# A change to a kernel

A Trainium2 kernel in Tile for eight cores. Each change is traced through the code before it is run; then its result is given, and at the end why.

## The reference

~~~python
import numpy as np
import jax
import jax.numpy as jnp
def _softmax(x, axis=-1):
    return jax.nn.softmax(x, axis=axis)
def _gelu(x):
    return jax.nn.gelu(x, approximate=True)
def _silu(x):
    return jax.nn.silu(x)
def _sigmoid(x):
    return jax.nn.sigmoid(x)
def _layernorm(x, axis=-1, eps=1e-05):
    m = jnp.mean(x, axis=axis, keepdims=True)
    v = jnp.var(x, axis=axis, keepdims=True)
    return (x - m) / jnp.sqrt(v + eps)
def _scatter_add(tgt, idx, src, axis=0):
    return tgt.at[idx].add(src)
def _segment_sum(src, seg, n):
    return jax.ops.segment_sum(src, seg, n)
kernel_name = 'mk_sandwich_d1_jaxref_r8_51b853'
def setup_float32(seed: int=0):
    np.random.seed(seed)
    _w = jnp.asarray
    def _L0_attn_setup():
        import jax, jax.numpy as jnp
        import numpy as np
        import math
        D_MODEL = 128
        NUM_HEADS = 16
        D_HEAD = D_MODEL // NUM_HEADS
        BATCH = 4
        SEQ = 256
        def _trunc_normal(key, shape, sd):
            return sd * jax.random.truncated_normal(key, -3.0, 3.0, shape, dtype=jnp.float32)
        key = jax.random.key(0)
        kx, kq, kk, kv, ko = jax.random.split(key, 5)
        sd = (2.0 / (NUM_HEADS * D_HEAD + D_MODEL)) ** 0.5
        x = jax.random.normal(kx, (BATCH, SEQ, D_MODEL), dtype=jnp.float32)
        WQ = _trunc_normal(kq, (NUM_HEADS, D_HEAD, D_MODEL), sd)
        WK = _trunc_normal(kk, (NUM_HEADS, D_HEAD, D_MODEL), sd)
        WV = _trunc_normal(kv, (NUM_HEADS, D_HEAD, D_MODEL), sd)
        WO = _trunc_normal(ko, (NUM_HEADS, D_MODEL, D_HEAD), sd)
        return {'x': x, 'WQ': WQ, 'WK': WK, 'WV': WV, 'WO': WO}
    _L0_attn_in = _L0_attn_setup()
    def _L0_ffn_setup():
        import jax, jax.numpy as jnp
        import numpy as np
        E, D, F = (8, 128, 512)
        B, S = (4, 256)
        def _layernorm(x, g, b, eps=1e-05):
            mu = jnp.mean(x, axis=-1, keepdims=True)
            var = jnp.var(x, axis=-1, keepdims=True)
            return (x - mu) * jax.lax.rsqrt(var + eps) * g + b
        key = jax.random.key(0)
        ks = jax.random.split(key, 5)
        return {'input_features': jax.random.normal(ks[0], (B, S, D), jnp.float32), 'centroids': jax.random.normal(ks[1], (E, D), jnp.float32) * 0.1, 'ln_g': jnp.ones((E, D), jnp.float32), 'ln_b': jnp.zeros((E, D), jnp.float32), 'w1': jax.random.normal(ks[2], (E, F, D), jnp.float32) * (1.0 / np.sqrt(D).astype(np.float32)), 'b1': jnp.zeros((E, F), jnp.float32), 'w2': jax.random.normal(ks[3], (E, D, F), jnp.float32) * (1.0 / np.sqrt(F).astype(np.float32)), 'b2': jnp.zeros((E, D), jnp.float32)}
    _L0_ffn_in = _L0_ffn_setup()
    _d = {'L0_attn_x': _L0_attn_in['x'], 'L0_attn_WQ': _L0_attn_in['WQ'], 'L0_attn_WK': _L0_attn_in['WK'], 'L0_attn_WV': _L0_attn_in['WV'], 'L0_attn_WO': _L0_attn_in['WO'], 'L0_ffn_centroids': _L0_ffn_in['centroids'], 'L0_ffn_ln_g': _L0_ffn_in['ln_g'], 'L0_ffn_ln_b': _L0_ffn_in['ln_b'], 'L0_ffn_w1': _L0_ffn_in['w1'], 'L0_ffn_b1': _L0_ffn_in['b1'], 'L0_ffn_w2': _L0_ffn_in['w2'], 'L0_ffn_b2': _L0_ffn_in['b2']}
    _x0 = _d['L0_attn_x']
    _d['L0_attn_x'] = jax.random.normal(jax.random.fold_in(jax.random.key(0), 1), (16, 256, 128), dtype=_x0.dtype)
    del _x0
    return _d
def reference_float32(L0_attn_x, L0_attn_WQ, L0_attn_WK, L0_attn_WV, L0_attn_WO, L0_ffn_centroids, L0_ffn_ln_g, L0_ffn_ln_b, L0_ffn_w1, L0_ffn_b1, L0_ffn_w2, L0_ffn_b2):
    def _L0_attn_ref(x, WQ, WK, WV, WO):
        import jax, jax.numpy as jnp
        import numpy as np
        import math
        D_MODEL = 128
        NUM_HEADS = 16
        D_HEAD = D_MODEL // NUM_HEADS
        BATCH = 4
        SEQ = 256
        def _trunc_normal(key, shape, sd):
            return sd * jax.random.truncated_normal(key, -3.0, 3.0, shape, dtype=jnp.float32)
        Q = jnp.einsum('bsd,hkd->bhsk', x, WQ)
        K = jnp.einsum('bsd,hkd->bhsk', x, WK)
        V = jnp.einsum('bsd,hkd->bhsk', x, WV)
        d_k = Q.shape[-1]
        scores = jnp.einsum('bhqd,bhkd->bhqk', Q, K) / math.sqrt(d_k)
        seq_len = x.shape[-2]
        causal = jnp.tril(jnp.ones((seq_len, seq_len), dtype=bool))
        scores = jnp.where(causal, scores, -jnp.inf)
        probs = jax.nn.softmax(scores, axis=-1)
        attn = jnp.einsum('bhqk,bhkv->bhqv', probs, V)
        return jnp.einsum('bhsv,hdv->bsd', attn, WO)
    def _L0_ffn_ref(input_features, centroids, ln_g, ln_b, w1, b1, w2, b2):
        import jax, jax.numpy as jnp
        import numpy as np
        E, D, F = (8, 128, 512)
        B, S = (4, 256)
        def _layernorm(x, g, b, eps=1e-05):
            mu = jnp.mean(x, axis=-1, keepdims=True)
            var = jnp.var(x, axis=-1, keepdims=True)
            return (x - mu) * jax.lax.rsqrt(var + eps) * g + b
        Bf, Sf, Df = input_features.shape
        x = input_features.reshape(-1, Df)
        aff = x @ centroids.T
        assign = jnp.argmax(aff, axis=1)
        order = jnp.argsort(assign)
        xs = x[order]
        es = assign[order]
        alpha = jax.nn.sigmoid(jnp.take_along_axis(aff[order], es[:, None], axis=1))
        nE = centroids.shape[0]
        y = jnp.zeros_like(xs)
        for e in range(nE):
            h = _layernorm(xs, ln_g[e], ln_b[e])
            h = jax.nn.relu(h @ w1[e].T + b1[e])
            ye = xs + h @ w2[e].T + b2[e]
            y = y + jnp.where((es == e)[:, None], ye, 0.0)
        out_sorted = alpha * y + (1.0 - alpha) * xs
        inv = jnp.argsort(order)
        return out_sorted[inv].reshape(Bf, Sf, Df)
    x = L0_attn_x
    x = x + _layernorm(_L0_attn_ref(_layernorm(x, axis=-1), L0_attn_WQ, L0_attn_WK, L0_attn_WV, L0_attn_WO), axis=-1)
    x = x + _layernorm(_L0_ffn_ref(_layernorm(x, axis=-1), L0_ffn_centroids, L0_ffn_ln_g, L0_ffn_ln_b, L0_ffn_w1, L0_ffn_b1, L0_ffn_w2, L0_ffn_b2), axis=-1)
    return x
_drawn_inputs = setup_float32
def setup_float32(seed=0):
    import zlib
    import numpy as np
    out = dict(_drawn_inputs(seed))
    spreads = {'L0_ffn_ln_g': (1.0, 0.2),
     'L0_ffn_ln_b': (0.0, 0.368),
     'L0_ffn_b1': (0.0, 0.375),
     'L0_ffn_b2': (0.0, 0.271)}
    factors = {}
    for name, (base, spread) in spreads.items():
        noise = np.random.default_rng([zlib.crc32(name.encode()), seed]).standard_normal(out[name].shape)
        drawn = base * np.exp(spread * noise) if base else spread * noise
        out[name] = jnp.asarray(drawn.astype(out[name].dtype))
    for name, factor in factors.items():
        out[name] = (out[name] * factor).astype(out[name].dtype)
    return out
def setup_inputs():
    return {k: jnp.asarray(v).astype(jnp.bfloat16) for k, v in setup_float32(0).items()}
def reference(**inputs):
    out = reference_float32(**{k: v.astype(jnp.float32) for k, v in inputs.items()})
    return jax.tree.map(lambda v: v.astype(jnp.bfloat16), out)
~~~

## The kernel

This version passes the check below.

~~~python
import numpy as np
from contextlib import ExitStack
import concourse.bass as bass
import concourse.tile as tile
from concourse import mybir
F32 = mybir.dt.float32
F16 = mybir.dt.float16
BF16 = mybir.dt.bfloat16
U16 = mybir.dt.uint16
ALU = mybir.AluOpType
ACTF = mybir.ActivationFunctionType
AX = mybir.AxisListType
EPS = 1e-5
GROUPS = [list(range(8))]
def input_shard_spec():
    c = ("core_a", "core_b", "hbm")
    return {
        "L0_attn_x": (c, None, None),
        "L0_ffn_w1": (c, None, None),
        "L0_ffn_w2": (c, None, None),
        "L0_ffn_ln_g": (c, None),
        "L0_ffn_ln_b": (c, None),
        "L0_ffn_b1": (c, None),
    }
def _bf16_bits(a):
    return (np.ascontiguousarray(a, dtype=np.float32).view(np.uint32) >> 16).astype(np.uint16)
def _consts():
    eye = np.eye(128, dtype=np.float32)
    cen = eye - 1.0 / 128.0
    sel = eye.copy()
    sel[127, :] = -1.0
    e127 = np.zeros((128, 128), np.float32)
    e127[0, 127] = 1.0
    small = np.zeros((128, 32), np.float32)
    for p in range(128):
        small[p, 16 + (p // 8) % 4] = 1.0
        small[p, 20 + p // 32] = 1.0
    small[:, 4] = EPS
    small[:, 5] = EPS * EPS
    small[:, 6] = 1.0
    small[:, 8:16] = 128.0 * (7 - np.arange(8))[None, :] + np.arange(128)[:, None]
    return np.concatenate(
        [eye.astype(np.float16).view(np.uint16), _bf16_bits(eye), _bf16_bits(cen), _bf16_bits(sel), _bf16_bits(e127),
         small.view(np.uint16)], axis=1)
def _slots():
    row = (128 * (7 - np.arange(8))[:, None] + np.arange(128)[None, :]).astype(np.float16).reshape(1, 1024)
    return np.repeat(row, 128, axis=0).view(np.uint16)
def kernel(tc, ins, outs):
    nc = tc.nc
    V, S, P, T, SY = nc.vector, nc.scalar, nc.gpsimd, nc.tensor, nc.sync
    x_in = ins["L0_attn_x"]
    out = outs[0]
    E = mybir.EngineType
    with ExitStack() as st:
        cp = st.enter_context(tc.sbuf_pool(name="cp", bufs=1))
        wk = st.enter_context(tc.sbuf_pool(name="wk", bufs=2))
        pp = st.enter_context(tc.sbuf_pool(name="pp", bufs=4))
        ps = st.enter_context(tc.psum_pool(name="ps", bufs=2))
        p1 = st.enter_context(tc.psum_pool(name="p1", bufs=1))
        st.enter_context(tc.manual_schedule())
        st_b = st.enter_context(ExitStack())
        pb = st_b.enter_context(tc.psum_pool(name="pb", bufs=2))
        def ct(shape, dt, name):
            return cp.tile(shape, dt, name=name)
        S.preload_act_table_set("natural_log_exp_and_others")
        cst = ct([128, 704], U16, "cst")
        xs = ct([128, 4, 128], BF16, "xs")
        wqkv = ct([128, 3, 128], BF16, "wqkv")
        xr = ct([128, 4, 128], BF16, "xr")
        w1e = ct([128, 4, 128], BF16, "w1e")
        w2e = ct([128, 4, 128], BF16, "w2e")
        wo = ct([128, 16, 8], BF16, "wo")
        gb = ct([128, 2], BF16, "gb")
        b1p = ct([128, 512], BF16, "b1p")
        b2t = ct([8, 128], BF16, "b2t")
        b2c = ct([128, 128], F16, "b2c")
        cenT = ct([128, 8], BF16, "cenT")
        SY.dma_start(out=xs[:, 0:2, :], in_=x_in[0].rearrange("(t p) d -> p t d", p=128))
        S.dma_start(out=cst[:], in_=nc.inline_tensor(_consts(), name="cst_table")[:, :])
        SY.dma_start(out=wqkv[:, 1, :], in_=ins["L0_attn_WK"].rearrange("h k d -> (h k) d"))
        S.dma_start(out=wqkv[:, 0, :], in_=ins["L0_attn_WQ"].rearrange("h k d -> (h k) d"))
        SY.dma_start(out=wqkv[:, 2, :], in_=ins["L0_attn_WV"].rearrange("h k d -> (h k) d"))
        SY.dma_start(out=xs[:, 2:4, :], in_=x_in[1].rearrange("(t p) d -> p t d", p=128))
        SY.dma_start(out=w1e[:], in_=ins["L0_ffn_w1"][0].rearrange("(c p) d -> p c d", p=128))
        SY.dma_start(out=gb[:, 0:1], in_=ins["L0_ffn_ln_g"].rearrange("a d -> d a"))
        SY.dma_start(out=gb[:, 1:2], in_=ins["L0_ffn_ln_b"].rearrange("a d -> d a"))
        warm = ct([128, 256], F16, "warm")
        P.memset(warm[:], 0.0)
        bank_a = p1.tile([128, 288], F32, name="bank_a")
        bank_b = p1.tile([128, 288], F32, name="bank_b")
        as_pv = lambda t: t[:].rearrange("p (t h k) -> p t h k", t=2, h=16)
        as_acc = lambda t: t[:, 0:256].rearrange("p (t d) -> p t d", t=2)
        def busy(n, w=256, bank=None):
            for _ in range(n):
                T.matmul((bank or bank_a)[:, 0:w], warm[:, 0:128], warm[:, 0:w], start=True, stop=True,
                         skip_group_check=True)
        busy(14)
        P.memset(b1p[:], 0.0)
        SY.dma_start(out=w2e[:], in_=ins["L0_ffn_w2"][0].rearrange("d (c f) -> d c f", c=4))
        SY.dma_start(out=b1p[0:1, :], in_=ins["L0_ffn_b1"][:, :])
        SY.dma_start(out=wo[:], in_=ins["L0_attn_WO"].rearrange("h d k -> d h k"))
        SY.dma_start(out=cenT[:], in_=ins["L0_ffn_centroids"].rearrange("e d -> d e"))
        slots = ct([128, 1024], U16, "slots")
        for b in range(2):
            SY.dma_start(out=xr[:, 2 * b:2 * b + 2, :], in_=x_in[b].rearrange("(p i) d -> p i d", i=2))
        SY.dma_start(out=slots[:], in_=nc.inline_tensor(_slots(), name="slot_table")[:, :])
        SY.dma_start(out=b2t[:], in_=ins["L0_ffn_b2"][:, :])
        ident = cst[:, 0:128].bitcast(F16)
        identb = cst[:, 128:256].bitcast(BF16)
        cmat = cst[:, 256:384].bitcast(BF16)
        sel = cst[:, 384:512].bitcast(BF16)
        e127 = cst[:, 512:640].bitcast(BF16)
        small = cst[:, 640:704].bitcast(F32)
        eps, eps2 = small[:, 4:5], small[:, 5:6]
        Va = ct([128, 4, 16, 9], F16, "Va")
        P.memset(Va[:, :, :, 8:9], 1.0)
        am = ct([128, 4, 128], F16, "am")
        P.memset(am[:], 0.0)
        P.memset(b2c[:], 0.0)
        xa = ct([128, 4, 128], F16, "xa")
        P.memset(xa[:, :, 127:128], 1.0)
        ones = ct([128, 1], BF16, "ones")
        P.memset(ones[:], 1.0)
        mv = ct([128, 4, 2], F32, "mv")
        st1 = ct([128, 4, 6], F32, "st1")
        rs1 = ct([128, 4], F32, "rs1")
        xnT = ct([128, 4, 128], F16, "xnT")
        Qm = ct([128, 4, 512], F16, "Qm")
        q16 = ct([128, 512], F16, "q16")
        Km = ct([128, 4, 512], F16, "Km")
        k16 = ct([128, 512], F16, "k16")
        wT = ct([128, 3, 128], F16, "wT")
        xf = xnT[:].rearrange("p t q -> p (t q)")
        def ln_stats(b):
            for t in (2 * b, 2 * b + 1):
                V.bn_stats(st1[:, t, :], xs[:, t, :])
            for t in (2 * b, 2 * b + 1):
                V.bn_aggr(mv[:, t, :], st1[:, t, :])
        def ln_rstd(b):
            ln = wk.tile([128, 2], F32, name="ln1")
            S.activation(ln[:], mv[:, 2 * b:2 * b + 2, 1], ACTF.Ln, bias=eps)
            S.activation(rs1[:, 2 * b:2 * b + 2], ln[:], ACTF.Exp, scale=-0.5)
        def ln_apply(b):
            pt = ps.tile([128, 2, 128], F16, name="ps")
            for i, t in enumerate((2 * b, 2 * b + 1)):
                xn = wk.tile([128, 128], F16, name="xn")
                V.tensor_scalar(xn[:], xs[:, t, :], mv[:, t, 0:1], rs1[:, t:t + 1], ALU.subtract, ALU.mult)
                T.transpose(pt[:, i, :], xn[:], ident)
            V.tensor_copy(xnT[:, 2 * b:2 * b + 2, :], pt[:])
        def sl(b):
            return slice(256 * b, 256 * b + 256)
        def scores(b, u):
            sc = pb.tile([128, 2, 512], F32, name="big")
            q0 = 256 * b
            for ii in range(2):
                j, i = u // 2, 2 * (u % 2) + ii
                T.matmul(sc[:, ii, 0:256], Km[:, j, q0:q0 + 128], Qm[:, i, q0:q0 + 256], start=True, stop=True)
                T.matmul(sc[:, ii, 256:384], Km[:, j, q0 + 128:q0 + 256], Qm[:, i, q0 + 128:q0 + 256], start=True, stop=True)
            return sc
        def exps(sc):
            pt = pp.tile([128, 2, 3, 128], BF16, name="pt")
            S.activation(pt[:].rearrange("p a c q -> p a (c q)"), sc[:, :, 0:384], ACTF.Exp, scale=float(8 ** -0.5))
            P.affine_select(out=pt[:, :, 0::2, :], in_=pt[:, :, 0::2, :], compare_op=ALU.is_ge, fill=0.0, base=0,
                            pattern=[[0, 2], [0, 2], [1, 128]], channel_multiplier=-1)
            return pt
        def pvmm(b, u, pv, pt):
            for ii in range(2):
                h = 4 * (2 * (u % 2) + ii) + u // 2
                T.matmul(pv[:, 1, h, :], pt[:, ii, 1, :], Va[:, 2 * b, h, :], start=True, stop=False)
                T.matmul(pv[:, 1, h, :], pt[:, ii, 2, :], Va[:, 2 * b + 1, h, :], start=False, stop=True)
                T.matmul(pv[:, 0, h, :], pt[:, ii, 0, :], Va[:, 2 * b, h, :], start=True, stop=True)
        woc = ct([128, 136], F16, "woc")
        xc = ct([128, 4, 8], F32, "xc")
        okay = ct([128, 4, 32], BF16, "okay")
        x1 = ct([128, 4, 128], F32, "x1")
        h16 = ct([128, 4, 128], F16, "h16")
        xm = ct([128, 8, 4, 128], F16, "xm")
        amT = ct([128, 4, 128], F16, "amT")
        yout = ct([128, 4, 128], BF16, "yout")
        wall = ct([128, 8, 1024], F16, "wall")
        def stages(V, S, P, T, wk, pp, ps, pz):
            def attention_safe(b, pv):
                q0 = 256 * b
                for h in range(16):
                    for t in range(2):
                        n = 128 * (t + 1)
                        sp = ps.tile([128, 256], F32, name="ps")
                        T.matmul(sp[:, 0:n], Qm[:, h // 4, q0 + 128 * t:q0 + 128 * t + 128], Km[:, h % 4, q0:q0 + n],
                                 start=True, stop=True)
                        sf = wk.tile([128, 256], F32, name="sf")
                        V.tensor_scalar_mul(sf[:, 0:n], sp[:, 0:n], float(8 ** -0.5))
                        P.affine_select(out=sf[:, 0:n], in_=sf[:, 0:n], compare_op=ALU.is_ge, fill=-3e38, base=128 * t,
                                        pattern=[[-1, n]], channel_multiplier=1)
                        nm = wk.tile([128, 1], F32, name="nm")
                        V.tensor_reduce(out=nm[:], in_=sf[:, 0:n], axis=AX.X, op=ALU.max)
                        V.tensor_scalar_mul(nm[:], nm[:], -1.0)
                        pe = wk.tile([128, 256], F16, name="pe")
                        S.activation(pe[:, 0:n], sf[:, 0:n], ACTF.Exp, bias=nm[:])
                        pT = ps.tile([128, 256], F16, name="ps")
                        for c in range(t + 1):
                            T.transpose(pT[:, 128 * c:128 * c + 128], pe[:, 128 * c:128 * c + 128], ident)
                        pq = wk.tile([128, 256], F16, name="pq")
                        V.tensor_copy(pq[:, 0:n], pT[:, 0:n])
                        for c in range(t + 1):
                            T.matmul(pv[:, t, h, :], pq[:, 128 * c:128 * c + 128], Va[:, 2 * b + c, h, :],
                                     start=(c == 0), stop=(c == t))
            def chain(b, pv):
                t0, t2 = 2 * b, 2 * b + 2
                pvf = pv.rearrange("p t h k -> p (t h) k")
                on = wk.tile([128, 32, 8], F16, name="on")
                rc = wk.tile([128, 32], F32, name="rc")
                V.reciprocal(rc[:], pvf[:, :, 8])
                V.tensor_tensor(out=on[:], in0=pvf[:, :, 0:8], in1=rc[:].unsqueeze(2).broadcast_to([128, 32, 8]), op=ALU.mult)
                P.tensor_scalar(okay[:, t0, :], rc[:], 2.0 ** -60, None, ALU.is_ge)
                P.tensor_scalar(okay[:, t0 + 1, :], rc[:], 2.0 ** 60, None, ALU.is_le)
                yield
                po = ps.tile([128, 256], F16, name="ps")
                for i in range(2):
                    T.transpose(po[:, 128 * i:128 * i + 128], on[:, 16 * i:16 * i + 16, :].rearrange("p h k -> p (h k)"), ident)
                oT = wk.tile([128, 256], F16, name="oT")
                V.tensor_copy(oT[:], po[:])
                yield
                pa = ps.tile([128, 2, 136], F32, name="ps")
                for i in range(2):
                    T.matmul(pa[:, i, :], oT[:, i::2], woc[:], start=True, stop=True)
                s2 = wk.tile([128, 2, 6], F32, name="s2")
                m2 = wk.tile([128, 2, 2], F32, name="m2")
                for i in range(2):
                    V.bn_stats(s2[:, i, :], pa[:, i, 0:128])
                for i in range(2):
                    V.bn_aggr(m2[:, i, :], s2[:, i, :])
                r2 = wk.tile([128, 2], F32, name="r2")
                ln2 = wk.tile([128, 2], F32, name="ln2")
                yield
                S.activation(ln2[:], m2[:, :, 1], ACTF.Ln, bias=eps)
                S.activation(r2[:], ln2[:], ACTF.Exp, scale=-0.5)
                pf = wk.tile([128, 2, 8], F32, name="pf")
                for i in range(2):
                    V.scalar_tensor_tensor(pf[:, i, :], pa[:, i, 128:136], r2[:, i:i + 1], xc[:, t0 + i, :], ALU.mult, ALU.add)
                def add(i):
                    V.scalar_tensor_tensor(x1[:, t0 + i, :], pa[:, i, 0:128], r2[:, i:i + 1], xr[:, t0 + i, :], ALU.mult, ALU.add)
                add(0)
                mx = wk.tile([128, 2], F32, name="mx")
                V.tensor_reduce(out=mx[:], in_=pf[:], axis=AX.X, op=ALU.max)
                add(1)
                oh = wk.tile([128, 2, 8], F32, name="oh")
                V.tensor_tensor(out=oh[:], in0=pf[:], in1=mx[:].unsqueeze(2).broadcast_to([128, 2, 8]), op=ALU.is_ge)
                s3 = wk.tile([128, 2, 6], F32, name="s3")
                V.bn_stats(s3[:, 0, :], x1[:, t0, :])
                at = wk.tile([128, 2, 8], F32, name="at")
                V.tensor_tensor(out=at[:], in0=oh[:], in1=small[:, 8:16].unsqueeze(1).broadcast_to([128, 2, 8]), op=ALU.mult)
                V.bn_stats(s3[:, 1, :], x1[:, t0 + 1, :])
                gid = wk.tile([128, 2], F32, name="gid")
                V.tensor_reduce(out=gid[:], in_=at[:], axis=AX.X, op=ALU.max)
                D = wk.tile([128, 2, 1024], F16, name="D")
                def diag(i, g, n=1):
                    V.tensor_scalar(D[:, i, 256 * g:256 * (g + n)], slots[:].bitcast(F16)[:, 256 * g:256 * (g + n)],
                                    gid[:, i:i + 1], al[:, i:i + 1], ALU.is_equal, ALU.mult)
                m3 = wk.tile([128, 2, 2], F32, name="m3")
                for i in range(2):
                    V.bn_aggr(m3[:, i, :], s3[:, i, :])
                yield
                r34 = wk.tile([128, 4], F32, name="r34")
                ln3 = wk.tile([128, 4], F32, name="ln3")
                S.activation(ln3[:, 0:2], m3[:, :, 1], ACTF.Ln, bias=eps)
                S.activation(ln3[:, 2:4], m3[:, :, 1], ACTF.Ln, scale=1.0 + EPS, bias=eps2)
                S.activation(r34[:], ln3[:], ACTF.Exp, scale=-0.5)
                yield
                al = wk.tile([128, 2], F32, name="al")
                V.tensor_tensor(out=al[:], in0=mx[:], in1=r34[:, 0:2], op=ALU.mult)
                S.activation(al[:], al[:], ACTF.Exp, scale=-1.0)
                for i in range(2):
                    V.tensor_scalar(xa[:, t0 + i, 0:127], x1[:, t0 + i, 0:127], m3[:, i, 0:1], r34[:, 2 + i:3 + i],
                                    ALU.subtract, ALU.mult)
                V.tensor_scalar_add(al[:], al[:], 1.0)
                V.reciprocal(al[:], al[:])
                diag(0, 0)
                diag(1, 0)
                yield
                def gather(g, copy):
                    pxm = ps.tile([128, 2, 256], F32, name="ps")
                    for i in range(2):
                        T.matmul(pxm[:, :, 128 * i:128 * i + 128], xa[:, t0 + i, :],
                                 D[:, i, 256 * g:256 * g + 256], start=True, stop=True)
                    copy(xm[:, 2 * g:2 * g + 2, t0:t2, :].rearrange("p e t q -> p e (t q)"), pxm[:])
                pxm = ps.tile([128, 2, 256], F32, name="ps")
                for i in range(2):
                    T.matmul(pxm[:, :, 128 * i:128 * i + 128], xa[:, t0 + i, :], D[:, i, 0:256], start=True, stop=True)
                for e in range(2):
                    S.copy(xm[:, e, t0:t2, :].rearrange("p t q -> p (t q)"), pxm[:, e, :])
                yield
                diag(0, 1)
                diag(1, 1)
                gather(1, V.tensor_copy)
                yield
                for i in range(2):
                    diag(i, 2, 2)
                gather(2, S.copy)
                V.tensor_tensor(out=am[:, t0:t2, 0:8], in0=small[:, 8:16].unsqueeze(1).broadcast_to([128, 2, 8]),
                                in1=gid[:].unsqueeze(2).broadcast_to([128, 2, 8]), op=ALU.is_equal)
                V.tensor_tensor(out=am[:, t0:t2, 0:8], in0=am[:, t0:t2, 0:8], in1=al[:].unsqueeze(2).broadcast_to([128, 2, 8]),
                                op=ALU.mult)
                yield
                gather(3, V.tensor_copy)
                for i in range(2):
                    P.tensor_scalar(h16[:, t0 + i, :], x1[:, t0 + i, :], m3[:, i, 0:1], r34[:, i:i + 1],
                                    ALU.subtract, ALU.mult)
                yield
                pT = ps.tile([128, 2, 128], F16, name="ps")
                for i in range(2):
                    T.transpose(pT[:, i, :], am[:, t0 + i, :], ident)
                V.tensor_copy(amT[:, t0:t2, :], pT[:])
            def moe(b, acc, relu_act):
                def w1_stage(e):
                    z = [pz.tile([128, 2, 256], F32, name="z") for _ in range(2)]
                    for c in range(4):
                        T.matmul(z[c // 2][:, c % 2, :], wall[:, e, 128 * c:128 * c + 128],
                                 xm[:, e, 2 * b:2 * b + 2, :].rearrange("p t q -> p (t q)"), start=True, stop=True)
                    zr = [pp.tile([128, 2, 256], F16, name=f"zr{k}") for k in range(2)]
                    S.activation(zr[0][:], z[0][:], ACTF.Relu)
                    if e in relu_act:
                        S.activation(zr[1][:], z[1][:], ACTF.Relu)
                    else:
                        V.tensor_scalar_max(zr[1][:], z[1][:], 0.0)
                    return zr
                def w2_stage(e, zr):
                    for c in range(4):
                        for i in range(2):
                            T.matmul(acc[:, i, :], zr[c // 2][:, c % 2, 128 * i:128 * i + 128],
                                     wall[:, e, 512 + 128 * c:640 + 128 * c],
                                     start=(e == 0 and c == 0 and i == 0), stop=False, skip_group_check=True)
                prev = []
                for e in range(8):
                    prev.append((e, w1_stage(e)))
                    if len(prev) > 1:
                        w2_stage(*prev.pop(0))
                    yield
                for i in range(2):
                    T.matmul(acc[:, i, :], amT[:, 2 * b + i, :], b2c[:], start=False, stop=False, skip_group_check=True)
                for i in range(2):
                    T.matmul(acc[:, i, :], ident, h16[:, 2 * b + i, :], start=False, stop=False, skip_group_check=True)
                w2_stage(*prev.pop(0))
            def final(b, acc):
                ss = wk.tile([128, 2], F32, name="ssy")
                sq = wk.tile([128, 2, 128], BF16, name="sqy")
                for i in range(2):
                    S.activation(sq[:, i, :], acc[:, i, :], ACTF.Square, accum_out=ss[:, i:i + 1])
                ln = wk.tile([128, 2], F32, name="lny")
                r5 = wk.tile([128, 2], F32, name="r5")
                S.activation(ln[:], ss[:], ACTF.Ln, scale=1.0 / 128, bias=eps)
                S.activation(r5[:], ln[:], ACTF.Exp, scale=-0.5)
                for i in range(2):
                    t = 2 * b + i
                    V.scalar_tensor_tensor(yout[:, t, :], acc[:, i, :], r5[:, i:i + 1], x1[:, t, :], ALU.mult, ALU.add)
            return attention_safe, chain, moe, final
        late = []
        class LatePool:
            def tile(self, *args, **kw):
                return late[0].tile(*args, **kw)
        attention_safe, chain, moe, final = stages(V, S, P, T, wk, pp, ps, LatePool())
        def run(gen, n=100):
            for _ in range(n):
                if next(gen, "end") == "end":
                    return
        ln_stats(0)
        ln_rstd(0)
        pw = pb.tile([128, 2, 128], BF16, name="big")
        T.transpose(pw[:, 1, :], wqkv[:, 1, :], identb)
        T.transpose(pw[:, 0, :], wqkv[:, 0, :], identb)
        S.copy(wT[:, 0:2, :], pw[:])
        busy(2, 128)
        ln_apply(0)
        busy(1)
        pk = ps.tile([128, 256], F32, name="ps")
        T.matmul(pk[:], wT[:, 1, :], xf[:, sl(0)], start=True, stop=True)
        pq = ps.tile([128, 256], F32, name="ps")
        T.matmul(pq[:], wT[:, 0, :], xf[:, sl(0)], start=True, stop=True)
        busy(2)
        S.activation(Km[:, 0, sl(0)], pk[:], ACTF.Copy, scale=small[:, 16:17])
        V.tensor_scalar(Qm[:, 0, sl(0)], pq[:], small[:, 20:21], None, ALU.mult)
        V.tensor_scalar(Qm[:, 2, sl(0)], pq[:], small[:, 22:23], None, ALU.mult)
        pw = pb.tile([128, 128], BF16, name="big")
        T.transpose(pw[:], wqkv[:, 2, :], identb)
        S.activation(Qm[:, 1, sl(0)], pq[:], ACTF.Copy, scale=small[:, 21:22])
        S.activation(Qm[:, 3, sl(0)], pq[:], ACTF.Copy, scale=small[:, 23:24])
        V.tensor_copy(k16[:, sl(0)], pk[:])
        pt = {}
        sc = {}
        def pv(w):
            pvmm(w // 8, w % 8, as_pv((bank_b, bank_a)[w // 8]), pt[w])
        def slot(u, side=lambda: None, fill=2, side2=lambda: None):
            b, v = divmod(u, 8)
            pt[u] = exps(sc[u])
            if u >= 2 and u != 9:
                pv(u - 2)
            side()
            busy(fill)
            if u + 2 < 16:
                sc[u + 2] = scores((u + 2) // 8, (u + 2) % 8)
            side2()
        def km(b, *js):
            for j in js:
                V.tensor_scalar(Km[:, j, sl(b)], k16[:, sl(b)], small[:, 16 + j:17 + j], None, ALU.mult)
        def qm(b, *js):
            for i in js:
                V.tensor_scalar(Qm[:, i, sl(b)], q16[:, sl(b)], small[:, 20 + i:21 + i], None, ALU.mult)
        def va(b):
            pvv = ps.tile([128, 2, 128], F32, name="ps")
            for i in range(2):
                T.matmul(pvv[:, i, :], xnT[:, 2 * b + i, :], wT[:, 2, :], start=True, stop=True)
            V.tensor_copy(Va[:, 2 * b:2 * b + 2, :, 0:8], pvv[:].rearrange("p t (h k) -> p t h k", h=16))
        sc[0] = scores(0, 0)
        sc[1] = scores(0, 1)
        V.tensor_copy(wT[:, 2, :], pw[:])
        km(0, 1)
        slot(0, lambda: va(0), 0)
        ln_stats(1)
        km(0, 2, 3)
        wpk = ct([128, 1024], F16, "wpk")
        w1T = ct([128, 512], BF16, "w1T")
        Lm = ct([128, 128], BF16, "Lm")
        gf = ct([128, 1], F32, "gf")
        qx = {}
        def prep1():
            q1 = ps.tile([128, 512], BF16, name="ps")
            for c in range(4):
                T.transpose(q1[:, 128 * c:128 * c + 128], w1e[:, c, :], identb)
            V.tensor_copy(w1T[:], q1[:])
            V.tensor_copy(gf[:], gb[:, 0:1])
            V.tensor_scalar_mul(Lm[:], sel, gf[:, 0:1])
            V.tensor_copy(Lm[:, 127:128], gb[:, 1:2])
        def prep2():
            q2 = ps.tile([128, 512], F32, name="ps")
            T.matmul(q2[:], Lm[:], w1T[:], start=True, stop=False)
            T.matmul(q2[:], e127, b1p[:], start=False, stop=True)
            V.tensor_copy(wpk[:, 0:512], q2[:])
        def prep3():
            q3 = ps.tile([128, 4, 128], F32, name="ps")
            for c in range(4):
                T.matmul(q3[:, c, :], w2e[:, c, :], cmat, start=True, stop=True)
            V.tensor_copy(wpk[:, 512:1024], q3[:].rearrange("f c d -> f (c d)"))
        ccen = ct([128, 8], F16, "ccen")
        def qkv1x():
            for i, t in enumerate((2, 3)):
                xn = wk.tile([128, 128], F16, name="xn")
                V.tensor_scalar(xn[:], xs[:, t, :], mv[:, t, 0:1], rs1[:, t:t + 1], ALU.subtract, ALU.mult)
                qx[i] = xn
        def qkv1a():
            pt = ps.tile([128, 2, 128], F16, name="ps")
            for i in range(2):
                T.transpose(pt[:, i, :], qx[i][:], ident)
            V.tensor_copy(xnT[:, 2:4, :], pt[:])
            q5 = ps.tile([128, 16], F32, name="ps")
            T.matmul(q5[:, 0:8], cmat, cenT[:], start=True, stop=True)
            V.tensor_copy(ccen[:], q5[:, 0:8])
        def qkv1b():
            pk = ps.tile([128, 256], F32, name="ps")
            T.matmul(pk[:], wT[:, 1, :], xf[:, sl(1)], start=True, stop=True)
            pq = ps.tile([128, 256], F32, name="ps")
            T.matmul(pq[:], wT[:, 0, :], xf[:, sl(1)], start=True, stop=True)
            V.tensor_copy(k16[:, sl(1)], pk[:])
            V.tensor_copy(q16[:, sl(1)], pq[:])
        def prep4():
            q4 = ps.tile([128, 136], F32, name="ps")
            T.matmul(q4[:, 0:128], wo[:].rearrange("d h k -> d (h k)"), cmat, start=True, stop=True)
            T.matmul(q4[:, 128:136], wo[:].rearrange("d h k -> d (h k)"), ccen[:], start=True, stop=True)
            V.tensor_copy(woc[:], q4[:])
        xrT = ct([128, 4, 128], BF16, "xrT")
        def resid_a():
            q6 = ps.tile([128, 4, 128], BF16, name="ps")
            for t in range(4):
                T.transpose(q6[:, t, :], xr[:, t, :], identb)
            V.tensor_copy(xrT[:], q6[:])
        def resid_b():
            q7 = ps.tile([128, 4, 8], F32, name="ps")
            for t in range(4):
                T.matmul(q7[:, t, :], xrT[:, t, :], ccen[:], start=True, stop=True)
            V.tensor_copy(xc[:], q7[:])
        def prep5():
            bs = ct([8, 1], F32, "bs")
            V.tensor_reduce(out=bs[:], in_=b2t[:], axis=AX.X, op=ALU.add)
            V.tensor_scalar_mul(bs[:], bs[:], -1.0 / 128)
            V.tensor_scalar_add(b2c[0:8, :], b2t[:], bs[:, 0:1])
        def flag_calc():
            pc = ps.tile([128, 128], F32, name="ps")
            T.matmul(pc[0:1, :], ones[:], okay[:].rearrange("p a b -> p (a b)"), start=True, stop=True)
            bad = wk.tile([1, 1], F32, name="bad")
            V.tensor_reduce(out=bad[:], in_=pc[0:1, :], axis=AX.X, op=ALU.add)
            badi = ct([1, 1], mybir.dt.int32, "badi")
            V.tensor_scalar(badi[:], bad[:], 128.0 * 128 - 0.5, None, ALU.is_lt)
            return badi
        def load_flag(badi):
            return nc.values_load(badi[0:1, 0:1], engines=[E.PE, E.Activation, E.DVE, E.Pool],
                                  skip_runtime_bounds_check_because="it only selects a branch")
        spare = {}
        for name, shape, dt in (
                ("sf", [128, 256], F32), ("nm", [128, 1], F32), ("pe", [128, 256], F16), ("pq", [128, 256], F16),
                ("rc", [128, 32], F32), ("on", [128, 32, 8], F16), ("oT", [128, 256], F16), ("s2", [128, 2, 6], F32),
                ("m2", [128, 2, 2], F32), ("ln2", [128, 2], F32), ("r2", [128, 2], F32), ("s3", [128, 2, 6], F32), ("m3", [128, 2, 2], F32),
                ("pf", [128, 2, 8], F32), ("mx", [128, 2], F32),
                ("oh", [128, 2, 8], F32), ("at", [128, 2, 8], F32), ("gid", [128, 2], F32), ("ln3", [128, 4], F32), ("r34", [128, 4], F32), ("D", [128, 2, 1024], F16),
                ("al", [128, 2], F32), ("zr0", [128, 2, 256], F16), ("zr1", [128, 2, 256], F16), ("ssy", [128, 2], F32), ("sqy", [128, 2, 128], BF16), ("lny", [128, 2], F32),
                ("r5", [128, 2], F32)):
            spare[name] = [ct(shape, dt, f"{name}_spare{k}") for k in range(2)]
        class Spare:
            def __init__(self, tiles, used):
                self.tiles, self.used, self.n = tiles, used, {}
            def tile(self, shape, dt, name):
                k = self.n[name] = self.n.get(name, 0) + 1
                t = self.tiles[name][k % 2]
                if k <= 2:
                    self.used.append(t)
                if name not in ("ps", "z"):
                    return t
                size = int(np.prod(shape[1:]))
                ap = (t[:] if dt == F32 else t[:].bitcast(dt))[:, 0:size]
                return ap if len(shape) == 2 else ap.rearrange("p (a b) -> p a b", a=shape[1])
        class OneByOne:
            def __init__(self, eng, sem, count):
                self.eng, self.sem, self.count = eng, sem, count
            def __getattr__(self, name):
                def issue(*args, **kw):
                    if self.count[0]:
                        self.eng.wait_ge(self.sem, self.count[0])
                    self.count[0] += 1
                    return getattr(self.eng, name)(*args, **kw).then_inc(self.sem, 1)
                return issue
        def safe(flag):
            sem, count = tc.alloc_semaphore("safe"), [0]
            fin = tc.alloc_semaphore("safe_done")
            with tc.If(flag > 0, preferred_fallthrough_block=False):
                psum = {"ps": [ps.tile([128, 512], F32, name="ps") for _ in range(2)],
                        "z": [late[0].tile([128, 512], F32, name="z") for _ in range(2)]}
                used = [bank_a, bank_b, Qm, Km, Va, cst, woc, xc, xr, okay, xa, slots, am, x1, h16, xm, amT, wall, b2c, yout]
                with tc.tile_critical(done={(fin, 1): used}):
                    sb = Spare(spare, used)
                    pm = Spare(psum, used)
                    att, cha, mo, fi = stages(*(OneByOne(e, sem, count) for e in (V, S, P, T)), sb, sb, pm, pm)
                    for b in range(2):
                        att(b, as_pv(bank_a))
                        run(cha(b, as_pv(bank_a)))
                        run(mo(b, as_acc(bank_b), ()))
                        if b == 0:
                            fi(0, as_acc(bank_b))
                    V.wait_ge(sem, count[0])
                    V.sem_inc(fin, 1)
        def send(b):
            every = ct([128, 8, 256], BF16, f"every{b}")
            with tc.collective(replica_groups=GROUPS, shared_outs=[every[:]], sems=1) as cc:
                (recv,) = cc.sems
                inc = cc.remote_dma_broadcast_einops(every[:], yout[:, 2 * b:2 * b + 2, :].rearrange("p t d -> p (t d)"),
                                                     remote_sem=recv, repeat="R p f -> S p R f")
                cc.wait_inc(recv, inc, acquire=[every[:]])
            SY.dma_start(out=out.rearrange("(r b) (p i) d -> b p r (i d)", b=2, i=2)[b], in_=every[:])
        slot(1, lambda: (ln_rstd(1), qkv1x()), 0)
        slot(2, prep1, 0)
        slot(3, qkv1a, 0)
        slot(4, qkv1b, 0, lambda: (km(1, 0), qm(1, 0, 1, 2, 3)))
        slot(5, prep2, 0)
        slot(6, prep3, 0, lambda: km(1, 1))
        with tc.collective(replica_groups=GROUPS, shared_outs=[wall[:]], sems=1) as cc:
            (recv,) = cc.sems
            inc = cc.remote_dma_broadcast_einops(wall[:], wpk[:], remote_sem=recv, repeat="R p f -> S p R f")
            cc.wait_inc(recv, inc, acquire=[wall[:]])
        slot(7, lambda: (va(1), resid_a()), 0, lambda: km(1, 2))
        ch0 = chain(0, as_pv(bank_b))
        ch1 = chain(1, as_pv(bank_a))
        c0 = lambda n=1: run(ch0, n)
        c1 = lambda n=1: run(ch1, n)
        slot(8, lambda: (prep4(), resid_b()), 0, lambda: (pv(7), c0()))
        slot(9, lambda: km(1, 3), 0, c0)
        slot(10, lambda: None, 0, c0)
        slot(11, prep5, 0)
        slot(12, lambda: None, 0, c0)
        slot(13, lambda: None, 0)
        slot(14, lambda: None, 0, lambda: busy(4, 256, bank_b))
        slot(15, c0, 0, lambda: busy(4, 256, bank_b))
        st_b.close()
        late.append(st.enter_context(tc.psum_pool(name="pz", bufs=4)))
        pv(14)
        c0()
        pv(15)
        busy(12, 256, bank_b)
        c0()
        c1()
        m0 = moe(0, as_acc(bank_b), range(8))
        run(m0, 1)
        c0()
        c1()
        run(m0, 1)
        c1()
        run(m0, 1)
        c0()
        c1()
        run(m0, 1)
        c0()
        run(m0, 1)
        c1()
        run(m0, 1)
        c1()
        run(m0, 1)
        c0()
        c1()
        run(m0, 1)
        c1()
        run(m0)
        m1 = moe(1, as_acc(bank_a), (6, 7))
        c1()
        run(m1, 1)
        c1()
        run(m1, 1)
        final(0, as_acc(bank_b))
        run(m1, 1)
        c1()
        run(m1, 1)
        badi = flag_calc()
        run(m1, 1)
        flag = load_flag(badi)
        run(m1)
        safe(flag)
        send(0)
        final(1, as_acc(bank_a))
        send(1)
~~~

## The check

Each version is built for the chip and then run in the instruction-level simulator with its race detector on. The run must end, and the outputs must be finite and agree with the reference within bounds. A version can fail by a data race, a semaphore race, a deadlock, NaN or inf, wrong values, a read of memory that it has not written, or a refusal by the build. The simulator fills memory that was never written with NaN and refuses most reads of bytes that still belong to an earlier tile. Tile gives a tile its slot at its first write; tiles of one tag take their slots in the order in which the code first writes them, while other ready work may be reordered; a deadlock over slots is found when the kernel is built. The race detector takes semaphore waits and drains, with what follows from them, as order. Queue order serves between TensorE's matmuls and transposes, except in the row-tile case below; on another engine it does not order a compute instruction's write after an earlier compute instruction's read, whatever the distance. It also counts as data races, when nothing orders them, two engines on one PSUM bank and 32-partition quadrant, reads included; two matmuls from different row tiles of one tiling mode into one bank and quadrant; and two Pool instructions in which different Q7 cores both read or both write the same 16 partitions, the cores being counted from each operand's start partition. A wait on an engine's compute instruction covers its earlier compute instructions. Most reads of SBUF or PSUM bytes last written under another tensor's name are refused, padding included.

## Change 1, to the kernel above

~~~diff
--- before.py
+++ after.py
@@ -537,11 +537,11 @@
                     pm = Spare(psum, used)
                     att, cha, mo, fi = stages(*(OneByOne(e, sem, count) for e in (V, S, P, T)), sb, sb, pm, pm)
                     for b in range(2):
-                        att(b, as_pv(bank_a))
-                        run(cha(b, as_pv(bank_a)))
-                        run(mo(b, as_acc(bank_b), ()))
+                        att(b, as_pv(bank_b))
+                        run(cha(b, as_pv(bank_b)))
+                        run(mo(b, as_acc(bank_a), ()))
                         if b == 0:
-                            fi(0, as_acc(bank_b))
+                            fi(0, as_acc(bank_a))
                     V.wait_ge(sem, count[0])
                     V.sem_inc(fin, 1)
         def send(b):
~~~

### Trace

1. There is one hunk, inside `safe(flag)`.
   - `att(b, as_pv(bank_a))` and `run(cha(b, as_pv(bank_a)))` move to `bank_b`.
   - `run(mo(b, as_acc(bank_b), ()))` moves to `bank_a`.
   - `fi(0, as_acc(bank_b))` moves to `bank_a`.
   - Tags, slots, semaphores `safe` and `safe_done`, shapes, instruction count and the `used` list stay as they were. Only two PSUM tiles trade roles inside the branch.

2. Are the new operands legal? `bank_a` and `bank_b` are both `p1.tile([128, 288], F32, ...)`, 1152 bytes per partition, each within one 2 KiB bank. `as_pv` needs 2*16*9 = 288 columns and `as_acc` takes columns 0:256. Either view fits either tile. The accesses are TensorE writes, VectorE and ScalarE reads. In `chain`, Pool reads only `rc` and other SBUF tiles, never `pv`. Legality closes.

3. Does the branch run on the drawn inputs? `okay` is 1 where `rc >= 2^-60` (t0) and where `rc <= 2^60` (t0+1). The scores come from layer-normed x with small weights, scaled by 8**-0.5, so each row sum of exps is a moderate positive number. All 128*128 entries of `okay` are 1. `pc` sums 128 ones per column over 128 columns: 16384. The test is `16384 < 16383.5`, false, so `badi` = 0 and `flag > 0` fails. The body is built but its instructions are not executed, on any core.

4. Can the build refuse the body? `OneByOne` counts one increment per engine call; the swap adds and removes none, so `V.wait_ge(sem, count[0])` has the same value and `fin` is still raised once. `used` begins `[bank_a, bank_b, Qm, ...]`, so the critical section declares both tiles whichever role each has. No tile is first written here that was not before: `bank_b` and `bank_a` have both been written by `pv` and `moe` in the main path. No slot wait changes.

5. What follows the branch? `final(1, as_acc(bank_a))` reads `acc` from `bank_a`. On the untaken path that holds the result of `m1 = moe(1, as_acc(bank_a), (6, 7))`, finished by the `run(m1)` before `safe(flag)`. `send(0)` reads `yout[:, 0:2, :]`, written by the main `final(0, as_acc(bank_b))`. Nothing there moves.

6. Would the branch be right if taken? Trip b=0: `att` writes `bank_b`, all 288 columns for h = 0..15 and t = 0,1; each group runs from `start=(c == 0)` to `stop=(c == t)` before the next one opens. `chain` reads `bank_b`. `moe` starts `bank_a` with `start=(e == 0 and c == 0 and i == 0)`; per the Trainium skill's page on PSUM, that clears the has-written bits of the whole bank over the written quadrants, so the i=1 half overwrites at its first matmul and old data does not leak. `fi(0)` reads `bank_a` into `yout[:, 0:2]`. Trip b=1: `att` refills `bank_b`, `moe` restarts `bank_a` after `fi(0)`, ordered by the `safe` semaphore chain. The branch leaves the batch-1 accumulator in `bank_a`, which is what `final(1, as_acc(bank_a))` reads.

7. How did the earlier text compare? It left the batch-1 accumulator in `bank_b` and softmax products in `bank_a`, so a taken branch would have fed `final(1)` the wrong tile. The changed text agrees with the reader outside; the old disagreement stayed unseen because of step 3.

8. Is there a new conflict with work around the branch? Main `final(0)` reads `bank_b` on ScalarE and VectorE, and the taken branch would now write `bank_b` first from TensorE. The body accesses `bank_b`, so the section is ordered after those reads, as it is after the `m1` writes to `bank_a`. The later read of `bank_a` waits through `done={(fin, 1): used}`. This closes.

9. Weighing: no fault was found. The riskiest access is `final(1)` reading `bank_a` after the branch; untaken, it is closed by `run(m1)`, and taken, by `mo(b, as_acc(bank_a), ())` with `V.sem_inc(fin, 1)`. The forecast is a pass, with main-path results unchanged.

Verdict before the run: it passes the check (chance of passing: 96 in 100).

### Result

The version passed the check.

## Why change 1 passed

A near version gave wrong values:

~~~text
AssertionError: relative error 4.371401e-01 > 2e-2
assert 0.4371401252892742 < 0.02
~~~

From that version to this one:

~~~diff
--- before.py
+++ after.py
@@ -488,5 +488,5 @@
             V.tensor_reduce(out=bad[:], in_=pc[0:1, :], axis=AX.X, op=ALU.add)
             badi = ct([1, 1], mybir.dt.int32, "badi")
-            V.tensor_scalar(badi[:], bad[:], 1e9, None, ALU.is_lt)
+            V.tensor_scalar(badi[:], bad[:], 128.0 * 128 - 0.5, None, ALU.is_lt)
             return badi
         def load_flag(badi):
@@ -538,9 +538,9 @@
                     att, cha, mo, fi = stages(*(OneByOne(e, sem, count) for e in (V, S, P, T)), sb, sb, pm, pm)
                     for b in range(2):
-                        att(b, as_pv(bank_a))
-                        run(cha(b, as_pv(bank_a)))
-                        run(mo(b, as_acc(bank_b), ()))
+                        att(b, as_pv(bank_b))
+                        run(cha(b, as_pv(bank_b)))
+                        run(mo(b, as_acc(bank_a), ()))
                         if b == 0:
-                            fi(0, as_acc(bank_b))
+                            fi(0, as_acc(bank_a))
                     V.wait_ge(sem, count[0])
                     V.sem_inc(fin, 1)
~~~

On the drawn inputs the guarded branch is skipped. By the code, `okay` sums to 16384, the threshold is `128.0 * 128 - 0.5`, so `badi` is 0. That no core takes the branch is borne out by two runs: the kernel above, with this threshold and the old banks, passes, and the near version, which differs from it only by `1e9`, fails. The changed lines then leave the main path's `bank_a` and `bank_b` alone.

The easiest place to break is the hand-over at the join: `final(1, as_acc(bank_a))` reads `bank_a` on either path. The line that keeps a taken branch right is `run(mo(b, as_acc(bank_a), ()))`, whose trip b=1 leaves the batch-1 sum there.

The near version differs in both hunks. `1e9` makes the test true, so the branch runs; `att` then fills `bank_a` and `mo` fills `bank_b`. After trip b=1, `final(1)` normalises columns 0:256 of attention products in `bank_a` instead of the MoE sum. The waits are still met, so nothing but values is wrong: `relative error 4.371401e-01 > 2e-2`. The deciding rule is from the code: producer in the arm and reader after the join must name one bank. The changed branch with the flag forced is not run.

On a chip. No chip run of this version is shown, and a pass in the simulator leaves that open.

The trace in hindsight. The forecast was right. Step 3 decides the run, since 128 ones in each of 128 columns give 16384, not below 16383.5. Step 7 named the old mismatch, and the near version's message bears it out. Step 3 estimates the exp sums without measuring them, but the pass of the kernel above beside the near version's failure bears out that the branch is skipped. The result leaves step 6 as reasoning from the code: the taken branch with the new banks is not run, and a pass with the branch skipped does not exercise it.

To carry over. When a rarely taken branch stands in for work that later code finishes, check that its last trip leaves the result in the same buffer the code after the join reads; a passing run that skips the branch does not test this.
